# A change to a kernel

A Trainium2 kernel in raw Bass. Each change is traced through the code before it is run; then its result is given, and at the end why.

## The inputs

From the reference program:

~~~python
kernel_name = 'mk_perceiver_d2_seqx_r2_3d34b5'
~~~

The reference program's inputs, by name, type and shape:

~~~text
x: float32 [8, 64, 512]
ctx_1024: float32 [8, 1601, 512]
L0_xattn_q_w: float32 [512, 512]
L0_xattn_q_b: float32 [512]
L0_xattn_k_w: float32 [512, 512]
L0_xattn_k_b: float32 [512]
L0_xattn_v_w: float32 [512, 512]
L0_xattn_v_b: float32 [512]
L0_xattn_o_w: float32 [512, 512]
L0_xattn_o_b: float32 [512]
L0_attn_Wq: float32 [512, 1024]
L0_attn_Wk: float32 [512, 1024]
L0_attn_Wv: float32 [512, 1024]
L0_attn_Wo: float32 [1024, 512]
L0_attn_bo: float32 [512]
L0_ffn_w_gate: float32 [1408, 512]
L0_ffn_w_up: float32 [1408, 512]
L0_ffn_w_down: float32 [512, 1408]
L1_xattn_Wq: float32 [512, 512]
L1_xattn_bq: float32 [512]
L1_xattn_Wk: float32 [512, 512]
L1_xattn_bk: float32 [512]
L1_xattn_Wv: float32 [512, 512]
L1_xattn_bv: float32 [512]
L1_xattn_Wo: float32 [512, 512]
L1_xattn_bo: float32 [512]
L1_xattn_rel_k_table: float32 [65, 32]
L1_xattn_rel_v_table: float32 [65, 32]
L1_attn_ln1_g: float32 [512]
L1_attn_ln1_b: float32 [512]
L1_attn_ln2_g: float32 [512]
L1_attn_ln2_b: float32 [512]
L1_attn_time_decay: float32 [512]
L1_attn_time_first: float32 [512]
L1_attn_time_mix_k: float32 [512]
L1_attn_time_mix_v: float32 [512]
L1_attn_time_mix_r: float32 [512]
L1_attn_att_Wk: float32 [512, 512]
L1_attn_att_Wv: float32 [512, 512]
L1_attn_att_Wr: float32 [512, 512]
L1_attn_att_Wo: float32 [512, 512]
L1_attn_cm_k: float32 [512]
L1_attn_cm_r: float32 [512]
L1_attn_ffn_Wk: float32 [2048, 512]
L1_attn_ffn_Wr: float32 [512, 512]
L1_attn_ffn_Wv: float32 [512, 2048]
L1_ffn_Win: float32 [512, 64]
L1_ffn_bin_: float32 [64]
L1_ffn_W1: float32 [64, 16]
L1_ffn_b1: float32 [64, 16]
L1_ffn_W2: float32 [64, 16]
L1_ffn_b2: float32 [64]
L1_ffn_Wout: float32 [64, 512]
L1_ffn_bout: float32 [512]
~~~

## The kernel

This version passes the check below. Parts that the changes do not touch are left out, as marked.

~~~python
from contextlib import ExitStack
import numpy as np
import concourse.bass as bass
from concourse import mybir
from concourse.alu_op_type import AluOpType as ALU
ACT = mybir.ActivationFunctionType
AX = mybir.AxisListType
F32 = mybir.dt.float32
F32R = mybir.dt.float32r
U32 = mybir.dt.uint32
P = 128
B, SQ, D = 8, 64, 512
SK = 1601
TOK = B * SQ
NT = TOK // P
KC = D // P
# ... lines 17 to 21 left out
HID = 4 * D
HC = HID // P
# ... lines 24 to 26 left out
    def __init__(self, eng, sem, base=0):
        self.eng, self.sem, self.n, self.base = eng, sem, 0, base
# ... lines 29 to 36 left out
class Region:
    def __init__(self, nc, at):
        self.nc, self.at, self.placed = nc, -(-at // 32) * 32, {}
    def tensor(self, name, shape, dt=F32):
        t = self.nc.alloc_sbuf_tensor_at(name, shape, dt, offset=self.at)
        self.placed[name] = (self.at, shape)
        self.at += -(-4 * int(np.prod(shape[1:])) // 32) * 32
        return t
    def rounded(self, name):
        at, shape = self.placed[name]
        return self.nc.alloc_sbuf_tensor_at(name + "_r", shape, F32R, offset=at)
# ... lines 48 to 67 left out
    def vector(self, dve, ch, src, dst):
        for t in range(NT):
            self.moments(ch, t, src)
        for t in range(NT):
            self.apply(dve, t, src, dst)
# ... lines 73 to 78 left out
    def tensor(self, pe, t, bank, src, ident):
        pe.wait_ge(self.tile_ready, t + 1)
        for c in range(KC):
            last = self.nc.tensor.transpose(bank[:, c * P:(c + 1) * P], src[:, t, c * P:(c + 1) * P], ident)
        last.then_inc(self.transposed, 1)
# ... lines 84 to 86 left out
def linear_to_tokens(nc, bank, xt, t, w, n0, n1, chunks=KC):
    for c in range(chunks):
        last = nc.tensor.matmul(bank[:, 0:n1 - n0], xt[:, c, t * P:(t + 1) * P], w[:, c, n0:n1],
                                start=(c == 0), stop=(c == chunks - 1))
    return last
def linear_to_features(nc, bank, w, g, xt, chunks=KC):
# ... lines 93 to 95 left out
def local_projections(nc, sem, s):
    with ExitStack() as ctx:
# ... lines 98 to 106 left out
        kv_ps, kv_out, q_ps, q_out = sem("kv_ps"), sem("kv_out"), sem("q_ps"), sem("q_out")
# ... lines 108 to 110 left out
        bank = s.bank
# ... lines 112 to 211 left out
def small_attention(nc, sem, s, name, dh, scale, mask, w_out, out_bias, prefetch, at, nm, pt_at=None, beside=None):
    with ExitStack() as ctx:
# ... lines 214 to 224 left out
        s_ps, s_free, shifted, exped, p_ready = (sem(name + n) for n in ("s_ps", "s_free", "shifted", "exped", "p_ready"))
        pt_ps, pt_out, o_ps, o_out, y_ps, x_done = (sem(name + n) for n in ("pt_ps", "pt_out", "o_ps", "o_out", "y_ps", "x_done"))
        xb_ready, dv = sem(name + "xb_ready"), sem(name + "dve_step")
        bank = s.bank
# ... lines 229 to 353 left out
def split_product(nc, bank, parts, chunks=KC):
    (w_hi, w_lo), (x_hi, x_lo) = parts
# ... lines 356 to 361 left out
def self_projections(nc, sem, s, nm):
    with ExitStack() as ctx:
        bq_zero = sem("bq1_zero")
        names = "k_ps k_out q_ps q_out v_ps v_out xt_hi xt_lo k_hi k_lo q_hi q_lo v_hi v_lo"
        S = {n: sem("b3_" + n) for n in names.split()}
        bank = s.bank
# ... lines 368 to 405 left out
        def _(act):
            def rounded(n, g):
                nc.scalar.copy(hi[n][:, :, group(g)], whole[n][:, :, group(g)]).then_inc(S[n + "_hi"], 1)
# ... lines 409 to 461 left out
        self.divided, self.rounded, self.done = (sem(name + "_" + n) for n in ("divided", "rounded", "done"))
# ... lines 463 to 498 left out
    def vector(self, dve, ch, count):
        for n in range(self.started, min(self.started + count, self.CHUNKS)):
            if n % (self.CHUNKS // 2) == 0:
                dve.wait_ge(self.s.loaded["wg" if n == 0 else "wu"], 16)
            self.fp4.divide(dve, ch, n, self.chunk(n))
            self.started = n + 1
            for k in range(self.CHUNKS):
                if k >= self.BY_POOL and (k + 2 == n or (n == self.CHUNKS - 1 and k + 2 > n)):
                    self.fp4.join(dve, self.nc.vector, k, self.chunk(k))
# ... lines 508 to 512 left out
def fp4_layer(nc, sem, s, nm, after):
# ... lines 514 to 531 left out
    bank = s.bank
# ... lines 533 to 539 left out
    flat = lambda w: w[:].rearrange("p r n -> p (r n)")
# ... lines 541 to 562 left out
    with nc.Block() as block:
# ... lines 564 to 632 left out
        def _(pe):
# ... lines 634 to 641 left out
            for kind, k in ORDER:
# ... lines 643 to 645 left out
                elif kind == "gu":
# ... lines 647 to 651 left out
                    linear_to_tokens(nc, bank(2 + k % 2), s.XT, t, wgT, a, b).then_inc(g_ps, 1)
                    linear_to_tokens(nc, bank(4 + k % 2), s.XT, t, wuT, a, b).then_inc(u_ps, 1)
                else:
# ... lines 655 to 657 left out
                    linear_to_tokens(nc, bank(6 + k % 2), hT, k, wdT, 0, D, IC).then_inc(y_ps, 1)
# ... lines 659 to 688 left out
VISITS_OF = [range(p * NCH, (p + 1) * NCH) for p in range(B + 1)]
UNITS = [[u for q in VISITS_OF[p] for u in units_of_visit(q)] for p in range(B + 1)]
ORDER = [u for units in UNITS for u in units]
NUMBER = {u: n for n, u in enumerate(ORDER)}
def on_dve(unit):
    kind, q, b, c, j = unit
    return kind == "k" and (c == 0 or (b == B - 1 and c == 1))
# ... lines 696 to 700 left out
def period(p):
    slots = 2 * len(UNITS[p])
    at = [[] for _ in range(slots + 8)]
    put = lambda slot, item: at[min(slot, slots + 7)].append(item)
    if p == B - 1:
        turns, lag, scored, spread = (lambda j: 16 + j // 2), 1, (21, 22, 24, 25, 27, 28, slots, slots), 31
    elif p == B:
# ... lines 708 to 710 left out
    if p >= 1:
        for kt in range(P_GROUPS):
            put(max(turns(2 * kt + 1) + lag, 2 * kt + 4 if p == B else 0), ("p", kt))
# ... lines 714 to 721 left out
        out += sorted(at[slot], key=lambda item: "ptrs".index(item[0]))
        if slot < slots:
            out.append(("u", slot))
    if p >= 1:
# ... lines 726 to 732 stand in the diff
    m = Region(nc, s.after_base)
    wv_hi, wv_lo = m.tensor("wv_hi", [P, KC, D], F32R), m.tensor("wv_lo", [P, KC, D], F32R)
    ctx_raw = [m.tensor(f"ctx_raw{r}", [P, KC, (FIRST_EVEN, CH)[r]]) for r in range(2)]
    ctx_hi = [m.tensor(f"ctx_hi{r}", [P, KC, (FIRST_EVEN, CH)[r]], F32R) for r in range(2)]
    ctx_lo = [m.rounded(f"ctx_raw{r}") for r in range(2)]
    K = [m.tensor(f"K{r}", [P, KC, (FIRST_EVEN, CH, CH)[r]]) for r in range(3)]
# ... lines 739 to 749 stand in the diff
    sel = m.tensor("sel", [PAIRS, OCT, P])
    relk, relv = m.tensor("relk", [P, SKEW]), m.tensor("relv", [EDGE, 2 * DH])
    kbias = m.tensor("kbias", [P, KC])
    one = m.tensor("one", [P, 1])
# ... lines 754 to 758 left out
    t6 = Region(nc, s.b6_free)
    rel_out = [t6.tensor(f"rel_out{r}", [P, OCT, 4, SKEW]) for r in range(2)]
    tv_last, bq = t6.tensor("tv_last", [P, DH]), t6.tensor("bq", [P, KC])
    zeros = t6.tensor("zeros", [P, PAIRS * SQ])
    assert s.late_end <= e_at <= s.b6_at and t6.at <= e_at + 4 * PAIRS * SK
    wk = Region(nc, s.xn_at)
# ... lines 765 to 774 stand in the diff
    o_all = bank(BANK_O)[:, 0:KC * SQ]
    def wait_copied(eng, unit):
        if unit[0] == "v":
            eng.wait_ge(S["v_out"], V_NTH[unit])
        elif on_dve(unit):
# ... lines 780 to 788 left out
    def wait_k_free(eng, b, c):
        if c == NCH - 1:
            eng.wait_ge(S["s_ps"], len(S_JOBS) * b + 4)
        elif b >= 1:
            eng.wait_ge(S["s_ps"], len(S_JOBS) * (b - 1) + (2, 8, 6)[c])
    def load_ctx(sp, q):
        b, c, _ = VISITS[q]
        r = q % 2
        if q >= 2:
            wait_projected(sp, q - 2)
# ... lines 799 to 804 stand in the diff
        sp.wait_ge(rel_stored[b % 2], 16 * (b // 2 + 1))
        for p in range(PAIRS):
            at = rel_scr[b, p]
            skewed = bass.AP(at.tensor, at.offset + SQ - 1, [[SQ * SKEW, 2], [SKEW - 1, SQ], [1, EDGE]])
            sp.dma_start(corr[:, p, :], skewed).then_inc(corr_loaded, 16)
    def exchange_near(sp, b):
        for o in range(OCT):
            sp.wait_ge(S["exped"], PAIRS * b + 4 * o + 4)
            if b >= 1 and o == 0:
                sp.wait_ge(S["near_loaded"], 16 * PAIRS * b)
            sp.dma_start(p_scr[4 * o:4 * o + 4, :, SQ:SKEW].rearrange("a p k -> p a k"),
                         E[:, 4 * o:4 * o + 4, 0:EDGE]).then_inc(S["e_stored"], 16)
        sp.wait_ge(S["e_stored"], 32 * (b + 1))
        if b >= 1:
            sp.wait_ge(S["t_ps"], T_GROUPS * b)
        for p in range(PAIRS):
            at = p_scr[p]
            skewed = bass.AP(at.tensor, at.offset + 1, [[SQ * SKEW, 2], [SKEW + 1, SQ], [1, EDGE]])
            sp.dma_start(near[:, p, :], skewed).then_inc(S["near_loaded"], 16)
    with nc.Block() as block:
        @block.sync
        def _(sp):
            load_ctx(sp, 0)
            load_ctx(sp, 1)
            sp.dma_start(bq[:], s.dram["b3q"]).then_inc(S["l_small"], 16)
            sp.dma_start(kbias[:], s.dram["b3k"]).then_inc(S["l_small"], 16)
            sp.dma_start(vbias[:], s.dram["b3v"].partition_broadcast(P)).then_inc(S["l_small"], 16)
            sp.dma_start(relk[:], s.dram["relk"]).then_inc(S["l_small"], 16)
            sp.dma_start(relv[:], s.dram["relv"]).then_inc(S["l_small"], 16)
            sp.dma_start(tv_last[:], s.dram["relv_last"].partition_broadcast(P)).then_inc(S["l_small"], 16)
            sp.dma_start(sel[:], s.dram["sel"]).then_inc(S["l_small"], 16)
# ... lines 836 to 853 stand in the diff
                        load_corr(sp, p + 1)
            for q in range(len(VISITS) - 2, len(VISITS)):
                wait_projected(sp, q)
            for n in ("w3o", "b3o", "vecs", "awk", "awv", "awr", "awo", "fwr"):
                src = s.dram[n].partition_broadcast(P) if n == "b3o" else s.dram[n]
                sp.dma_start(s.late[n][:], src).then_inc(s.loaded[n], 16)
        @block.gpsimd
        def _(pool):
            nc.gpsimd.memset(one[:], 1.0).then_inc(S["one_set"], 1)
            nc.gpsimd.memset(zeros[:], 0.0).then_inc(S["zeroed"], 1)
            pool.wait_ge(S["one_set"], 1)
            for q in range(len(VISITS)):
# ... lines 866 to 869 left out
                nc.gpsimd.tensor_tensor(ctx_hi[r][:, :, 0:n], ctx_raw[r][:, :, 0:n],
                                        one[:].unsqueeze(1).broadcast_to([P, KC, n]), ALU.mult).then_inc(S["split_hi"], 1)
                pool.wait_ge(S["split_hi"], q + 1)
                nc.gpsimd.tensor_tensor(ctx_lo[r][:, :, 0:n], ctx_raw[r][:, :, 0:n], ctx_hi[r][:, :, 0:n].bitcast(F32),
                                        ALU.subtract).then_inc(S["split_lo"], 1)
        @block.tensor
        def _(pe):
# ... lines 877 to 882 left out
            def half_unit(unit, second):
                kind, q, b, c, j = unit
                n, r = NUMBER[unit], q % 2
                dst = bank(4 + n % 2)
                if not second:
# ... lines 888 to 892 left out
                    if q == 0:
                        pe.wait_ge(S["v_lo"], 1)
                        if kind == "k":
                            pe.wait_ge(S["k_lo"], KC)
# ... lines 897 to 908 left out
                if second:
                    last.then_inc(S[kind + "_ps"], 1)
# ... lines 911 to 924 left out
            def scores(b, job):
# ... lines 926 to 930 left out
                if b == 0 and job == 0:
                    pe.wait_ge(S["rel_out_act"], 2 * B)
                    pe.wait_ge(S["rel_out_dve"], 2 * B)
                else:
                    pe.wait_ge(S["s_out"], 4 * (b * len(S_JOBS) + job))
# ... lines 936 to 940 left out
                last.then_inc(S["s_ps"], 1)
            def turn(b, j):
                last_batch = b == B - 1
                dst = bank((BANK_T, 0, 1)[j % 3] if last_batch else BANK_T)
                if j == 0:
                    pe.wait_ge(S["r_out"], 2 * b)
                    if last_batch:
                        pe.wait_ge(S["s_out"], 4 * B * len(S_JOBS))
                else:
                    pe.wait_ge(S["et_out"], T_GROUPS * b + max(j - 2 if last_batch else j, 0))
                kt, o = divmod(j, 2)
                if kt < KT_TILES:
                    k0, n = keys_of_tile(kt)
                    pe.wait_ge(S["exped"], PAIRS * b + 4 * o + 4)
                    src = lambda p: E[:, p, k0:k0 + n]
                else:
                    n = EDGE
                    pe.wait_ge(S["near_loaded"], 16 * PAIRS * (b + 1))
                    src = lambda p: near[:, p, :]
                for r in range(4):
                    last = nc.tensor.transpose(dst[0:n, r * P:(r + 1) * P], src(4 * o + r), s.ident[:])
                last.then_inc(S["t_ps"], 1)
            def weigh(b, kt):
                pe.wait_ge(S["et_out"], T_GROUPS * b + 2 * kt + 2)
                if kt == 0:
                    pe.wait_ge(S["normed"], b)
# ... lines 967 to 979 left out
                last.then_inc(S["pv_done"], 1)
            def spread_inverse(b, step):
                if step == 0:
                    pe.wait_ge(S["et_out"], T_GROUPS * (b + 1))
                    pe.wait_ge(S["inverted"], b + 1)
                    last = nc.tensor.transpose(bank(BANK_T)[0:PAIRS, 0:P], inverse[:], s.ident[:])
                else:
                    pe.wait_ge(S["r_out"], 2 * b + 1)
# ... lines 988 to 990 left out
                last.then_inc(S["r_ps"], 1)
            for p, ba, items in PERIODS:
                for kind, k in items:
                    if kind == "u":
                        half_unit(UNITS[p][k // 2], k % 2)
                        if p == 0 and k % 2 and k // 2 < B:
                            relative(k // 2)
                    elif kind == "s":
                        scores(p, k)
                    elif kind == "t":
                        turn(ba, k)
                    elif kind == "p":
                        weigh(ba, k)
                    elif kind == "r":
                        spread_inverse(ba, k)
        @block.scalar
        def _(act):
# ... lines 1008 to 1015 left out
            for g in range(KC):
                nc.scalar.copy(wk_hi[:, g], raw_k[:, g]).then_inc(S["k_hi"], 1)
# ... lines 1018 to 1025 left out
            def relative_copy(b):
# ... lines 1027 to 1029 left out
                for r in range(2):
                    nc.scalar.copy(rel_out[b % 2][:, :, r, :],
                                   bank(r)[:, 0:OCT * SKEW].rearrange("p (o k) -> p o k", o=OCT)).then_inc(S["rel_out_act"], 1)
            def turned(b, j):
                kt = j // 2
                n = EDGE if kt == KT_TILES else keys_of_tile(kt)[1]
                src = bank((BANK_T, 0, 1)[j % 3] if b == B - 1 else BANK_T)
# ... lines 1037 to 1042 stand in the diff
                if b >= 1:
                    act.wait_ge(S["inverted"], b)
                for p in range(PAIRS):
                    nc.scalar.activation(E[:, p, :], E[:, p, :], ACT.Exp, scale=scale, bias=peak[:, p:p + 1],
                                         accum_out=total[:, p:p + 1]).then_inc(S["exped"], 1)
            def inverse_copy(b, step):
                act.wait_ge(S["r_ps"], 2 * b + step + 1)
                if step == 0:
                    nc.scalar.copy(inverse_rows[:], bank(BANK_T)[0:PAIRS, 0:P]).then_inc(S["r_out"], 1)
                else:
# ... lines 1053 to 1060 stand in the diff
                            k_copy(unit)
                        if p == 0 and k // 2 < B:
                            relative_copy(k // 2)
                    elif kind == "t":
                        turned(ba, k)
                    elif kind == "s" and k == len(S_JOBS) - 1:
                        exponentials(p)
                    elif kind == "r":
                        inverse_copy(ba, k)
        @block.vector
        def _(dve):
# ... lines 1072 to 1076 left out
            v.tensor_tensor(wv_lo[:], raw_v[:], wv_hi[:].bitcast(F32), ALU.subtract).then_inc(S["v_lo"], 1)
# ... lines 1078 to 1082 left out
            ch.add(v.tensor_tensor(relk[:, 0:SKEW - 1], relk[:, 0:SKEW - 1],
                                   relk[:, SKEW - 1:SKEW].broadcast_to([P, SKEW - 1]), ALU.subtract))
            ch.link(v.tensor_tensor(relv[:].rearrange("p (h d) -> p h d", h=2), relv[:].rearrange("p (h d) -> p h d", h=2),
                                    over(tv_last[0:EDGE, 0:DH], 1, 2), ALU.subtract))
            dve.wait_ge(S["bias_ready"], KC)
            v.memset(relk[:, SKEW - 1:SKEW], 0.0).then_inc(S["relk_ready"], 1)
            for g in range(KC):
                dve.wait_ge(S["k_hi"], g + 1)
                v.tensor_tensor(wk_lo[:, g], raw_k[:, g], wk_hi[:, g].bitcast(F32), ALU.subtract).then_inc(S["k_lo"], 1)
# ... lines 1092 to 1098 left out
            def v_copy(unit):
# ... lines 1100 to 1102 left out
                if at >= V_RING:
                    ob, okt = divmod(at - V_RING, KT_TILES)
                    dve.wait_ge(S["pv_done"], ob * P_GROUPS + okt + 1)
# ... lines 1106 to 1114 left out
            def score_copies(b, job):
                c, o = S_JOBS[job]
                k0, n = keys_of_chunk(c)
                dve.wait_ge(S["s_ps"], b * len(S_JOBS) + job + 1)
                if b >= 1:
                    dve.wait_ge(S["t_ps"], T_GROUPS * (b - 1) + 2 * (tiles_of_chunk(c)[-1] + 1))
                if c == 0:
                    dve.wait_ge(corr_loaded, 16 * PAIRS * (b + 1))
                    dve.wait_ge(S["e_stored"], 32 * b)
                    first = s.PS[:, 0:4, 0:EDGE]
                    v.tensor_tensor(first, first, corr[:, 4 * o:4 * o + 4, :], ALU.add).then_inc(S["corrected"], 1)
                    dve.wait_ge(S["corrected"], OCT * b + o + 1)
                if b == 0 and job == 0:
                    for r in range(2):
                        dve.wait_ge(rel_stored[r], 16 * (B // 2))
                    dve.wait_ge(S["p_zeroed"], 16)
                    dve.wait_ge(S["k_lo"], KC)
                    dve.wait_ge(S["q_out"], KC)
                for r in range(4):
                    p = 4 * o + r
                    v.tensor_scalar(E[:, p, k0:k0 + n], bank(r)[:, 0:n], 1.0, None, ALU.mult, ALU.max,
                                    accum_out=tops[:, p, c:c + 1]).then_inc(S["s_out"], 1)
                if job == len(S_JOBS) - 1:
                    dve.wait_ge(S["s_out"], 4 * (b + 1) * len(S_JOBS))
                    ch.link(v.tensor_reduce(peak[:], tops[:], AX.X, ALU.max))
                    v.tensor_scalar(peak[:], peak[:], -scale, None, ALU.mult).then_inc(S["peaked"], 1)
            def invert(b):
                dve.wait_ge(S["exped"], PAIRS * (b + 1))
                if b >= 1:
                    dve.wait_ge(S["r_ps"], 2 * b - 1)
                v.reciprocal(inverse[:], total[:]).then_inc(S["inverted"], 1)
# ... lines 1146 to 1155 stand in the diff
                            v_copy(unit)
                        elif on_dve(unit):
                            k_copy(unit)
                        if p == 0 and k // 2 < B:
                            relative_copy(k // 2)
                    elif kind == "s":
                        score_copies(p, k)
                    elif kind == "t" and k == 6:
                        invert(ba)
                    elif kind == "norm":
                        normalise(ba)
def late_weights(nc, s):
    m = Region(nc, s.after_base)
    s.x0, s.vecs, s.fwr = m.tensor("x0", [P, NT, D]), m.tensor("vecs", [P, len(VECS), KC]), m.tensor("fwr", [P, KC, D])
    s.after_x0 = m.at
    s.aw = {n: m.tensor(n, [P, KC, D]) for n in ("awk", "awv", "awr", "awo")}
    s.after_aw = m.at
    s.w3o, s.b3o = m.tensor("w3o", [P, KC, D]), m.tensor("b3o", [P, D])
    s.late = {"w3o": s.w3o, "b3o": s.b3o, "vecs": s.vecs, "fwr": s.fwr, **s.aw}
    s.late_end = m.at
    s.b8 = Region(nc, nc.sbuf_usable_end // 32 * 32 - 4 * HC * KC * P)
    s.fwk_at = s.b8.at
    s.fwk = s.b8.tensor("fwk", [P, HC, KC, P])
def cross_output(nc, sem, s, nm, nm2):
    wo, bo = s.w3o, s.b3o
    dv = sem("b8_dve_step")
    y_ps, x_done, xb = (sem("b8_" + n) for n in ("y_ps", "x_done", "xb"))
    bank = s.bank
# ... lines 1184 to 1190 stand in the diff
            for t in range(NT):
                linear_to_tokens(nc, bank(4 + t), s.YT, t, wo, 0, D).then_inc(y_ps, 1)
        @block.gpsimd
        def _(pool):
            pool.wait_ge(s.loaded["b3o"], 16)
# ... lines 1196 to 1218 left out
VECS = ("ln1_g", "ln1_b", "mix_k", "mix_v", "mix_r", "first", "decay", "ln2_g", "ln2_b", "cm_k", "cm_r")
# ... lines 1220 to 1222 left out
class Turned:
    def __init__(self, nc, sem, s, name, vec, gain, bias):
        self.nc, self.s, self.gain, self.bias = nc, s, vec(gain), vec(bias)
        self.turned, self.ready, self.diff = (sem(name + n) for n in ("turned", "ready", "diff"))
    def tensor(self, pe, nm):
        s = self.s
        pe.wait_ge(nm.tile_ready, NT)
        for c in range(KC):
            for t in range(NT):
                last = self.nc.tensor.transpose(s.bank(c)[:, t * P:(t + 1) * P], s.XN[:, t, c * P:(c + 1) * P], s.ident[:])
            last.then_inc(self.turned, 1)
    def scalar(self, act, xa):
        for c in range(KC):
            act.wait_ge(self.turned, c + 1)
            self.nc.scalar.activation(xa[:, c, :, 1:], self.s.bank(c).rearrange("p (b q) -> p b q", b=B), ACT.Identity,
                                      bias=self.bias[:, c:c + 1], scale=self.gain[:, c:c + 1]).then_inc(self.ready, 1)
    def pool(self, pool, xa, diff):
        self.nc.gpsimd.memset(xa[:, :, :, 0:1], 0.0).then_inc(self.diff, 1)
        pool.wait_ge(self.diff, 1)
        for c in range(KC):
            pool.wait_ge(self.ready, c + 1)
            self.nc.gpsimd.tensor_tensor(diff[:, c], xa[:, c, :, 1:], xa[:, c, :, 0:SQ], ALU.subtract).then_inc(self.diff, 1)
    def vector(self, dve, xa, diff, mixes, mixed):
        for mix, out in mixes:
            for c in range(KC):
                dve.wait_ge(self.diff, c + 2)
                self.nc.vector.scalar_tensor_tensor(out[:, c], diff[:, c], mix[:, c:c + 1], xa[:, c, :, 0:SQ],
                                                    ALU.mult, ALU.add).then_inc(mixed, 1)
def time_mix(nc, sem, s, nm, after):
    m = Region(nc, s.after_aw)
    vec = lambda n: s.vecs[:, VECS.index(n), :]
# ... lines 1254 to 1256 left out
    xa, diff = padded("xa"), batched("diff")
    xk, xv, xr = batched("xk"), batched("xv"), batched("xr")
    kp, vp, gate, top, fade = padded("kp"), padded("vp"), batched("gate"), padded("top"), padded("fade")
# ... lines 1260 to 1267 left out
    tr = Turned(nc, sem, s, "b9_", vec, "ln1_g", "ln1_b")
    names = ("mixed k_ps v_ps r_ps k_in v_in gate_in pads dve_step decay_exp top_done a_dve a_pool "
             "exps num_pool out_done gated y_ps x_done").split()
    S = {n: sem("b9_" + n) for n in names}
    bank = s.bank
    row = lambda ap: ap.rearrange("p b q -> p (b q)")
    with nc.Block() as block:
        @block.tensor
        def _(pe):
# ... lines 1277 to 1287 left out
            for t in range(NT):
                pe.wait_ge(S["v_in"], KC)
                linear_to_tokens(nc, bank(t), gate[:].rearrange("p c b q -> p c (b q)"), t, w["awo"], 0, D).then_inc(S["y_ps"], 1)
        @block.scalar
        def _(act):
            act.wait_ge(s.loaded["vecs"], 16)
            nc.scalar.activation(wneg[:], vec("decay"), ACT.Exp).then_inc(S["decay_exp"], 1)
            tr.scalar(act, xa)
            split = lambda b: b.rearrange("p (b q) -> p b q", b=B)
            for o in range(KC):
                act.wait_ge(S["k_ps"], o + 1)
                nc.scalar.copy(kp[:, o, :, 1:], split(bank(4 + o))).then_inc(S["k_in"], 1)
            for o in range(KC):
# ... lines 1301 to 1305 left out
                nc.scalar.copy(vp[:, o, :, 1:], split(bank(o))).then_inc(S["v_in"], 1)
            for o in range(KC):
                act.wait_ge(S["r_ps"], o + 1)
                nc.scalar.activation(gate[:, o], split(bank(4 + o)), ACT.Sigmoid).then_inc(S["gate_in"], 1)
        @block.gpsimd
        def _(pool):
# ... lines 1312 to 1314 left out
            for o in range(KC):
                pool.wait_ge(S["top_done"], 2 * o + 2)
                nc.gpsimd.tensor_tensor(p1[:, o], top[:, o, :, 0:SQ], p_now[:, o % 2], ALU.subtract).then_inc(S["a_pool"], 1)
                nc.gpsimd.tensor_tensor(p4[:, o, :, 1:], kp[:, o, :, 1:], top[:, o, :, 1:], ALU.subtract).then_inc(S["a_pool"], 1)
            for o in range(KC):
                pool.wait_ge(S["exps"], 4 * o + 4)
                pool.wait_ge(S["v_in"], o + 1)
                nc.gpsimd.tensor_tensor(row(top[:, o]), row(p4[:, o]), row(vp[:, o]), ALU.mult).then_inc(S["num_pool"], 1)
                nc.gpsimd.tensor_tensor(out_now[:, o, :, 1:], p2[:, o], vp[:, o, :, 1:], ALU.mult).then_inc(S["num_pool"], 1)
            for o in range(KC):
                pool.wait_ge(S["gate_in"], o + 1)
                pool.wait_ge(S["out_done"], o + 1)
                nc.gpsimd.tensor_tensor(gate[:, o], num[:, o], gate[:, o], ALU.mult).then_inc(S["gated"], 1)
# ... lines 1328 to 1330 left out
        def _(dve):
            ch = Chain(dve, S["dve_step"])
            v = nc.vector
            dve.wait_ge(s.loaded["vecs"], 16)
            dve.wait_ge(S["decay_exp"], 1)
            ch.link(v.tensor_scalar(wneg[:], wneg[:], -1.0, None, ALU.mult))
            for o in range(KC):
                ch.add(v.tensor_copy(row(fade[:, o]), wneg[:, o:o + 1].broadcast_to([P, B * PADDED])))
            ch.sync()
            ch.link(v.memset(fade[:, :, :, 0:1], RESET))
            tr.vector(dve, xa, diff, ((vec("mix_k"), xk), (vec("mix_v"), xv), (vec("mix_r"), xr)), S["mixed"])
            dve.wait_ge(S["pads"], 4)
            def exponents(o):
# ... lines 1344 to 1348 left out
                first, past, now = vec("first")[:, o:o + 1], top[:, o, :, 0:SQ], top[:, o, :, 1:]
# ... lines 1350 to 1352 left out
                v.scalar_tensor_tensor(p2[:, o], k, first, p_now[:, o % 2], ALU.add, ALU.subtract).then_inc(S["a_dve"], 1)
                v.scalar_tensor_tensor(p3[:, o, :, 1:], past, wneg[:, o:o + 1], now, ALU.add, ALU.subtract).then_inc(S["a_dve"], 1)
            def sums(o):
                dve.wait_ge(S["exps"], 4 * o + 4)
                dve.wait_ge(S["a_pool"], 2 * (2 + o % 2) + 2)
                ch.link(v.tensor_tensor_scan(row(sum_1[:, o]), row(p3[:, o]), row(p4[:, o]), 0.0, ALU.mult, ALU.add))
                ch.add(v.tensor_tensor(den[:, o % 2], p1[:, o], sum_1[:, o, :, 0:SQ], ALU.mult))
                dve.wait_ge(S["num_pool"], 2 * o + 2)
                ch.link(v.tensor_tensor_scan(row(sum_v[:, o]), row(p3[:, o]), row(top[:, o]), 0.0, ALU.mult, ALU.add))
                ch.add(v.tensor_tensor(num[:, o], p1[:, o], sum_v[:, o, :, 0:SQ], ALU.mult))
# ... lines 1363 to 1365 left out
                v.tensor_tensor(num[:, o], num[:, o], den[:, o % 2], ALU.mult).then_inc(S["out_done"], 1)
# ... lines 1367 to 1373 left out
                dve.wait_ge(S["x_done"], t + 1)
                after.moments(ch, t, s.x0)
                after.apply(dve, t, s.x0, s.XN)
def channel_mix(nc, sem, s, nm, after):
    m = Region(nc, s.after_x0)
    vec = lambda n: s.vecs[:, VECS.index(n), :]
    fwk = s.fwk
    fwk_lo, fwk_hi = s.b8.rounded("fwk"), m.tensor("fwk_hi", [P, HC, KC, P], F32R)
    grouped = lambda x: x.rearrange("p g c n -> p g (c n)")
    hidden, hidden_lo = grouped(fwk[:]), grouped(fwk_lo[:])
# ... lines 1384 to 1420 stand in the diff
                after.pool(pool, t)
# ... lines 1422 to 1430 stand in the diff
                for w, x in ((fwk_hi[:], xk_hi[:]), (fwk_hi[:], xk_lo[:]), (fwk_lo[:], xk_hi[:])):
                    for c in range(KC):
# ... lines 1433 to 1444 stand in the diff
                for x, w in ((hidden_hi, fwv_hi[:]), (hidden_hi, fwv_lo[:]), (hidden_lo, fwv_hi[:])):
                    for g in range(HC):
                        last = nc.tensor.matmul(bank(4 + t), x[:, g, t * P:(t + 1) * P], w[:, g, :], start=(k == 0), stop=(k == 3 * HC - 1))
                        k += 1
                last.then_inc(S["kv_ps"], 1)
# ... lines 1450 to 1498 stand in the diff
                    rest_of_hidden(g - 1)
            rest_of_hidden(HC - 1)
            for t in range(NT):
                out = flat(y[:])[:, t]
                dve.wait_ge(S["kv_ps"], t + 1)
                dve.wait_ge(S["gate_in"], t + 1)
                dve.wait_ge(S["x_sum"], t + 1)
                ch.link(v.tensor_tensor(out, bank(4 + t), gate[:, t, :], ALU.mult))
# ... lines 1507 to 1510 left out
def kan_layer(nc, sem, s, nm):
    HALF = KAN_I // 2
    m = Region(nc, s.after_x0)
    win, wout, bout = s.kan["win"], s.kan["wout"], s.kan["bout"]
    kan = s.kan["kan"]
    loaded = s.loaded["kan"]
    w1, b1, w2 = kan[:, 0:HALF], kan[:, HALF:2 * HALF], kan[:, 2 * HALF:3 * HALF]
    unit, inner, acc = m.tensor("unit", [P, TOK]), m.tensor("inner", [P, 3, TOK]), m.tensor("acc", [P, TOK])
    S = {n: sem("b11_" + n) for n in "u_ps unit inner acc xb y_ps x_done stored".split()}
    bank = s.bank
    with nc.Block() as block:
        @block.sync
        def _(sp):
            for t in range(NT):
                sp.wait_ge(S["x_done"], t + 1)
                sp.dma_start(s.out[:, t, :], s.X[:, t, :]).then_inc(S["stored"], 16)
            sp.wait_ge(S["stored"], 16 * NT)
        @block.gpsimd
        def _(pool):
            pool.wait_ge(loaded, 64)
# ... lines 1531 to 1533 left out
        def _(pe):
# ... lines 1535 to 1537 left out
            pe.wait_ge(loaded, 64)
# ... lines 1539 to 1554 left out
        def _(dve):
            for i in range(HALF):
                dve.wait_ge(S["inner"], i + 1)
                if i == 0:
                    nc.vector.tensor_scalar(acc[:], inner[:, 0, :], w2[:, 0:1], kan[:, 3 * HALF + 1:3 * HALF + 2],
                                            ALU.mult, ALU.add).then_inc(S["acc"], 1)
                else:
                    dve.wait_ge(S["acc"], i)
                    nc.vector.scalar_tensor_tensor(acc[:], inner[:, i % 3, :], w2[:, i:i + 1], acc[:], ALU.mult, ALU.add).then_inc(S["acc"], 1)
# ... lines 1564 to 1569 left out
def perceiver_kernel(nc, dram, out):
    s = Shared()
    s.dram, s.out = dram, out
    with ExitStack() as kept:
        sem = lambda name: kept.enter_context(nc.semaphore(name))
        s.PS = kept.enter_context(nc.psum_tensor("PS", [P, 8, D], F32))
        s.bank = lambda i: s.PS[:, i, :]
# ... lines 1577 to 1584 left out
        s.w, s.loaded = {}, {}
# ... lines 1586 to 1671 left out
def kernel(**inputs):
# ... lines 1673 to 1676 left out
    dram = {n: nc.dram_tensor("in_" + n, a.shape, mybir.dt.from_np(a.dtype), kind="ExternalInput").ap()
# ... lines 1678 to 1682 left out
~~~

## The check

Each version is built for the chip and then run in the instruction-level simulator with its race detector on. The run must end, and the outputs must be finite and agree with the reference within bounds. A version can fail by a data race, a semaphore race, a deadlock, NaN or inf, wrong values, a read of memory that it has not written, or a refusal by the build. The simulator fills memory that was never written with NaN and refuses most reads of bytes that still belong to an earlier tile. The race detector takes semaphore waits and drains, with what follows from them, as order. Queue order serves between TensorE's matmuls and transposes, except in the row-tile case below; on another engine it does not order a compute instruction's write after an earlier compute instruction's read, whatever the distance. It also counts as data races, when nothing orders them, two engines on one PSUM bank and 32-partition quadrant, reads included; two matmuls from different row tiles of one tiling mode into one bank and quadrant; and two Pool instructions in which different Q7 cores both read or both write the same 16 partitions, the cores being counted from each operand's start partition. A wait on an engine's compute instruction covers its earlier compute instructions. Most reads of SBUF or PSUM bytes last written under another tensor's name are refused, padding included.

## Change 1, to the kernel above

~~~diff
--- before.py
+++ after.py
@@ -726,7 +726,10 @@
         out += [("norm", 0)]
     return out
 PERIODS = [(p, p - 1, period(p)) for p in range(B + 1)]
+PIECES, PIECE_RING = 2 * HC, 4
+PIECES_AFTER = [range(i * PIECES // len(UNITS[0]), (i + 1) * PIECES // len(UNITS[0])) for i in range(len(UNITS[0]))]
 def cross_attention(nc, sem, s, nm):
+    s.split_scr = nc.dram_tensor("split_scr", [2, PIECES, P, D], F32, kind="Internal").ap()
     rel_scr = nc.dram_tensor("rel_scr", [B, PAIRS, P, SKEW], F32, kind="Internal").ap()
     p_scr = nc.dram_tensor("p_scr", [PAIRS, P, SKEW], F32, kind="Internal").ap()
     bank = s.bank
@@ -739,11 +742,16 @@
     K.append(K[1])
     e_at = m.at
     E = m.tensor("E", [P, PAIRS, SK])
+    et_at = m.at
     ET = m.tensor("ET", [P, ET_RING, D])
     corr = m.tensor("corr", [P, PAIRS, EDGE])
     near = m.tensor("near", [P, PAIRS, EDGE])
     qT = m.tensor("qT", [P, KC, TOK])
+    yt_at = m.at
     s.YT = m.tensor("YT", [P, KC, TOK])
+    over_et, over_yt = Region(nc, et_at), Region(nc, yt_at)
+    piece_raw = over_et.tensor("piece_raw", [P, PIECE_RING, D])
+    piece_lo, piece_hi = over_et.rounded("piece_raw"), over_yt.tensor("piece_hi", [P, PIECE_RING, D], F32R)
     vbias = m.tensor("vbias", [P, D])
     spread = m.tensor("spread", [P, OCT * P])
     inverse, inverse_rows = m.tensor("inverse", [P, PAIRS]), m.tensor("inverse_rows", [PAIRS, P])
@@ -765,10 +773,12 @@
     wk_hi, wk_lo = wk.tensor("wk_hi", [P, KC, D], F32R), wk.tensor("wk_lo", [P, KC, D], F32R)
     names = ("l_small zeroed p_zeroed one_set q_ps q_out v_hi v_lo k_hi k_lo dve_step bias_ready relk_ready "
              "split_hi split_lo k_ps v_ps k_out_act k_out_dve v_out rel_ps rel_out_act rel_out_dve "
-             "s_ps corrected s_out peaked exped t_ps et_out pv_done r_ps r_out inverted normed e_stored near_loaded").split()
+             "s_ps corrected s_out peaked exped t_ps et_out pv_done r_ps r_out inverted normed piece_hi piece_lo e_stored near_loaded").split()
     S = {n: sem("x_" + n) for n in names}
     ctx_loaded = [sem(f"x_ctx_loaded{r}") for r in range(2)]
     corr_loaded = sem("x_corr_loaded")
+    piece_loaded = [sem(f"x_piece_loaded{r}") for r in range(PIECE_RING)]
+    piece_stored = [sem(f"x_piece_stored{r}") for r in range(PIECE_RING)]
     rel_stored = [sem(f"x_rel_stored{r}") for r in range(2)]
     scale = DH ** -0.5
     BANK_T, BANK_O = 6, 7
@@ -799,6 +809,20 @@
         src = s.dram["ctx_first"][b] if c == 0 else s.dram["ctx"][b, c - 1]
         n = FIRST_EVEN if c == 0 else CH
         sp.dma_start(ctx_raw[r][:, :, 0:n], src).then_inc(ctx_loaded[r], 16)
+    def load_piece(sp, i):
+        r = i % PIECE_RING
+        if i >= PIECE_RING:
+            sp.wait_ge(piece_stored[r], 32 * (i // PIECE_RING))
+        src = s.dram["fwk"][:, i].rearrange("p c n -> p (c n)") if i < HC else s.dram["fwv"][:, i - HC]
+        sp.dma_start(piece_raw[:, r, :], src).then_inc(piece_loaded[r], 16)
+    def store_piece(sp, i):
+        r = i % PIECE_RING
+        sp.wait_ge(S["piece_hi"], i + 1)
+        sp.dma_start(s.split_scr[0, i], piece_hi[:, r, :].bitcast(F32)).then_inc(piece_stored[r], 16)
+        sp.wait_ge(S["piece_lo"], i + 1)
+        sp.dma_start(s.split_scr[1, i], piece_lo[:, r, :].bitcast(F32)).then_inc(piece_stored[r], 16)
+        if i + PIECE_RING < PIECES:
+            load_piece(sp, i + PIECE_RING)
     def load_corr(sp, b):
         if b >= 1:
             sp.wait_ge(S["corrected"], OCT * b)
@@ -836,18 +860,31 @@
             sp.wait_ge(S["zeroed"], 1)
             sp.dma_start(p_scr[:, :, 0:SQ].rearrange("a p k -> p a k"),
                          zeros[:].rearrange("p (a k) -> p a k", k=SQ)).then_inc(S["p_zeroed"], 16)
+            for i in range(PIECE_RING):
+                load_piece(sp, i)
             for b in range(B):
                 sp.wait_ge(S["rel_out_act"], 2 * (b + 1))
                 sp.wait_ge(S["rel_out_dve"], 2 * (b + 1))
                 sp.dma_start(rel_scr[b].rearrange("a p k -> p a k"),
                              rel_out[b % 2][:].rearrange("p o r k -> p (o r) k")).then_inc(rel_stored[b % 2], 16)
+                for i in PIECES_AFTER[b]:
+                    store_piece(sp, i)
             load_corr(sp, 0)
             sp.wait_ge(S["p_zeroed"], 16)
+            stored = PIECES_AFTER[B - 1][-1] + 1
             for p, ba, items in PERIODS:
                 for c in range(NCH):
                     q = p * NCH + c
                     if 2 <= q:
                         load_ctx(sp, q)
+                    if p == 0 and c >= 2:
+                        for i in range(stored, stored + 7):
+                            store_piece(sp, i)
+                        stored += 7
+                    if p == 1 and c < 2:
+                        for i in range(stored, (stored + PIECES) // 2 if c == 0 else PIECES):
+                            store_piece(sp, i)
+                        stored = (stored + PIECES) // 2
                     if ba >= 0 and c == {B - 1: 3, B: 2}.get(p, 1):
                         exchange_near(sp, ba)
                     if c == 3 and p + 1 < B:
@@ -1037,6 +1074,9 @@
                 act.wait_ge(S["t_ps"], T_GROUPS * b + j + 1)
                 if b * P_GROUPS + kt >= 2:
                     act.wait_ge(S["pv_done"], b * P_GROUPS + kt - 1)
+                elif j == 0:
+                    for r in range(PIECE_RING):
+                        act.wait_ge(piece_stored[r], 32 * (PIECES // PIECE_RING))
                 nc.scalar.copy(ET[0:n, j % ET_RING, :], src[0:n, :]).then_inc(S["et_out"], 1)
             def exponentials(b):
                 act.wait_ge(S["peaked"], b + 1)
@@ -1053,8 +1093,15 @@
                     if b >= 1:
                         act.wait_ge(S["normed"], b)
                     nc.scalar.copy(spread[:], bank(BANK_T)[:, 0:OCT * P]).then_inc(S["r_out"], 1)
+            def piece_round(i):
+                r = i % PIECE_RING
+                act.wait_ge(piece_loaded[r], 16 * (i // PIECE_RING + 1))
+                nc.scalar.copy(piece_hi[:, r, :], piece_raw[:, r, :]).then_inc(S["piece_hi"], 1)
             for p, ba, items in PERIODS:
                 for kind, k in items:
+                    if p == 0 and kind == "u" and k % 2:
+                        for i in PIECES_AFTER[k // 2]:
+                            piece_round(i)
                     if kind == "u" and k % 2:
                         unit = UNITS[p][k // 2]
                         if unit[0] == "k" and not on_dve(unit):
@@ -1146,10 +1193,21 @@
             def normalise(b):
                 dve.wait_ge(S["r_out"], 2 * (b + 1))
                 dve.wait_ge(S["pv_done"], P_GROUPS * (b + 1))
+                if b == 0:
+                    for r in range(PIECE_RING):
+                        dve.wait_ge(piece_stored[r], 32 * (PIECES // PIECE_RING))
                 v.tensor_tensor(s.YT[:, :, b * SQ:(b + 1) * SQ], o_all.rearrange("p (g q) -> p g q", g=KC),
                                 spread[:].rearrange("p (g q) -> p g q", g=KC), ALU.mult).then_inc(S["normed"], 1)
+            def piece_rest(i):
+                r = i % PIECE_RING
+                dve.wait_ge(S["piece_hi"], i + 1)
+                v.tensor_tensor(piece_lo[:, r, :], piece_raw[:, r, :], piece_hi[:, r, :].bitcast(F32),
+                                ALU.subtract).then_inc(S["piece_lo"], 1)
             for p, ba, items in PERIODS:
                 for kind, k in items:
+                    if p == 0 and kind == "u" and k % 2:
+                        for i in PIECES_AFTER[k // 2]:
+                            piece_rest(i)
                     if kind == "u" and k % 2:
                         unit = UNITS[p][k // 2]
                         if unit[0] == "v":
@@ -1184,7 +1242,8 @@
     with nc.Block() as block:
         @block.sync
         def _(sp):
-            sp.dma_start(s.fwk[:], s.dram["fwk"]).then_inc(s.loaded["fwk"], 16)
+            sp.dma_start(s.fwk[:].rearrange("p g c n -> p g (c n)"),
+                         s.split_scr[1, 0:HC].rearrange("g p n -> p g n")).then_inc(s.loaded["fwk"], 16)
         @block.tensor
         def _(pe):
             pe.wait_ge(s.loaded["w3o"], 16)
@@ -1384,37 +1443,36 @@
     hidden_hi = grouped(fwk_hi[:])
     fwv, fwv_hi = m.tensor("fwv", [P, HC, D]), m.tensor("fwv_hi", [P, HC, D], F32R)
     fwv_lo = m.rounded("fwv")
+    GROUP = HC // 4
     xa, diff = m.tensor("xa2", [P, KC, B, PADDED]), m.tensor("diff2", [P, KC, B, SQ])
     xr, gate = m.tensor("xr2", [P, KC, B, SQ]), m.tensor("gate2", [P, NT, D])
     over = Region(nc, s.xn_at)
     xk, xk_hi = over.tensor("xk2", [P, KC, B, SQ]), over.tensor("xk2_hi", [P, KC, B, SQ], F32R)
     xk_lo = over.rounded("xk2")
-    y, one = xr, m.tensor("one2", [P, 1])
+    y = xr
     s.kan = {n: m.tensor(n, shape) for n, shape in (("win", [P, KC, P]), ("wout", [P, D]), ("kan", [P, 3 * KAN_I // 2 + 2]), ("bout", [P, D]))}
     assert m.at <= s.fwk_at, m.at - s.fwk_at
     tr = Turned(nc, sem, s, "b10_", vec, "ln2_g", "ln2_b")
-    S = {n: sem("b10_" + n) for n in ("l_v mixed k_hi k_lo x_hi x_lo h_ps relu squared h_hi h_lo one v_split r_ps gate_in kv_ps "
+    S = {n: sem("b10_" + n) for n in ("mixed mixed_r x_hi x_lo h_ps relu squared h_hi h_lo r_ps gate_in kv_ps "
                                       "x_sum x_done dve_step").split()}
+    l_k, l_v_hi, l_v_lo = [sem(f"b10_l_k{j}") for j in range(4)], sem("b10_l_v_hi"), sem("b10_l_v_lo")
     bank = s.bank
     flat = lambda x: x.rearrange("p c b q -> p c (b q)")
     AHEAD = 4
     with nc.Block() as block:
         @block.sync
         def _(sp):
-            sp.dma_start(fwv[:], s.dram["fwv"]).then_inc(S["l_v"], 16)
+            for j in range(4):
+                gs = slice(j * GROUP, (j + 1) * GROUP)
+                sp.dma_start(hidden_hi[:, gs].bitcast(F32), s.split_scr[0, gs].rearrange("g p n -> p g n")).then_inc(l_k[j], 16)
+            sp.dma_start(fwv_hi[:].bitcast(F32), s.split_scr[0, HC:PIECES].rearrange("g p n -> p g n")).then_inc(l_v_hi, 16)
+            sp.dma_start(fwv[:], s.split_scr[1, HC:PIECES].rearrange("g p n -> p g n")).then_inc(l_v_lo, 16)
             for n, t in s.kan.items():
                 src = s.dram[n].partition_broadcast(P) if n == "bout" else s.dram[n]
                 sp.dma_start(t[:], src).then_inc(s.loaded["kan"], 16)
         @block.gpsimd
         def _(pool):
-            nc.gpsimd.memset(one[:], 1.0).then_inc(S["one"], 1)
             tr.pool(pool, xa, diff)
-            pool.wait_ge(S["one"], 1)
-            pool.wait_ge(S["l_v"], 16)
-            for g in range(HC):
-                nc.gpsimd.tensor_tensor(fwv_hi[:, g], fwv[:, g], one[:].broadcast_to([P, D]), ALU.mult).then_inc(S["v_split"], 1)
-                pool.wait_ge(S["v_split"], 2 * g + 1)
-                nc.gpsimd.tensor_tensor(fwv_lo[:, g], fwv[:, g], fwv_hi[:, g].bitcast(F32), ALU.subtract).then_inc(S["v_split"], 1)
             for t in range(NT):
                 nc.gpsimd.tensor_tensor(s.X[:, t, :], s.X[:, t, :], s.x0[:, t, :], ALU.add).then_inc(S["x_sum"], 1)
             for t in range(NT):
@@ -1422,9 +1480,15 @@
         @block.tensor
         def _(pe):
             tr.tensor(pe, nm)
+            pe.wait_ge(s.loaded["fwr"], 16)
+            pe.wait_ge(S["mixed_r"], KC)
+            pe.wait_ge(tr.ready, KC)
+            for t in range(NT):
+                linear_to_tokens(nc, bank(t), flat(xr[:]), t, s.fwr, 0, D).then_inc(S["r_ps"], 1)
+            pe.wait_ge(s.loaded["fwk"], 16)
             pe.wait_ge(S["x_lo"], KC)
             for g in range(HC):
-                pe.wait_ge(S["k_lo"], g + 1)
+                pe.wait_ge(l_k[g // GROUP], 16)
                 if g >= 4:
                     pe.wait_ge(S["relu"], g - 3)
                 k = 0
@@ -1433,12 +1497,8 @@
                         last = nc.tensor.matmul(bank(4 + g % 4), w[:, g, c, :], flat(x)[:, c], start=(k == 0), stop=(k == 3 * KC - 1))
                         k += 1
                 last.then_inc(S["h_ps"], 1)
-            pe.wait_ge(s.loaded["fwr"], 16)
-            pe.wait_ge(S["mixed"], 2 * KC)
-            pe.wait_ge(tr.ready, KC)
-            for t in range(NT):
-                linear_to_tokens(nc, bank(t), flat(xr[:]), t, s.fwr, 0, D).then_inc(S["r_ps"], 1)
-            pe.wait_ge(S["v_split"], 2 * HC)
+            pe.wait_ge(l_v_hi, 16)
+            pe.wait_ge(l_v_lo, 16)
             pe.wait_ge(S["h_lo"], HC)
             for t in range(NT):
                 k = 0
@@ -1450,49 +1510,35 @@
         @block.scalar
         def _(act):
             tr.scalar(act, xa)
-            act.wait_ge(s.loaded["fwk"], 16)
-            def key_weights(g):
-                nc.scalar.copy(fwk_hi[:, g], fwk[:, g]).then_inc(S["k_hi"], 1)
             def round_hidden(g):
                 act.wait_ge(S["squared"], g + 1)
                 nc.scalar.copy(hidden_hi[:, g], hidden[:, g]).then_inc(S["h_hi"], 1)
-            for g in range(AHEAD):
-                key_weights(g)
             for c in range(KC):
                 act.wait_ge(S["mixed"], c + 1)
                 nc.scalar.copy(xk_hi[:, c], xk[:, c]).then_inc(S["x_hi"], 1)
+            for t in range(NT):
+                act.wait_ge(S["r_ps"], t + 1)
+                nc.scalar.activation(gate[:, t, :], bank(t), ACT.Sigmoid).then_inc(S["gate_in"], 1)
             for g in range(HC):
-                if g + AHEAD < HC:
-                    key_weights(g + AHEAD)
                 act.wait_ge(S["h_ps"], g + 1)
                 nc.scalar.activation(hidden[:, g], bank(4 + g % 4), ACT.Relu).then_inc(S["relu"], 1)
                 if g >= 1:
                     round_hidden(g - 1)
             round_hidden(HC - 1)
-            for t in range(NT):
-                act.wait_ge(S["r_ps"], t + 1)
-                nc.scalar.activation(gate[:, t, :], bank(t), ACT.Sigmoid).then_inc(S["gate_in"], 1)
         @block.vector
         def _(dve):
             ch = Chain(dve, S["dve_step"])
             v = nc.vector
-            def key_weights(g):
-                dve.wait_ge(S["k_hi"], g + 1)
-                v.tensor_tensor(fwk_lo[:, g], fwk[:, g], fwk_hi[:, g].bitcast(F32), ALU.subtract).then_inc(S["k_lo"], 1)
             def rest_of_hidden(g):
                 dve.wait_ge(S["h_hi"], g + 1)
                 v.tensor_tensor(hidden_lo[:, g], hidden[:, g], hidden_hi[:, g].bitcast(F32), ALU.subtract).then_inc(S["h_lo"], 1)
             dve.wait_ge(tr.turned, KC)
+            tr.vector(dve, xa, diff, ((vec("cm_r"), xr),), S["mixed_r"])
             tr.vector(dve, xa, diff, ((vec("cm_k"), xk),), S["mixed"])
-            for g in range(AHEAD):
-                key_weights(g)
             for c in range(KC):
                 dve.wait_ge(S["x_hi"], c + 1)
                 v.tensor_tensor(xk_lo[:, c], xk[:, c], xk_hi[:, c].bitcast(F32), ALU.subtract).then_inc(S["x_lo"], 1)
-            tr.vector(dve, xa, diff, ((vec("cm_r"), xr),), S["mixed"])
             for g in range(HC):
-                if g + AHEAD < HC:
-                    key_weights(g + AHEAD)
                 dve.wait_ge(S["relu"], g + 1)
                 v.tensor_tensor(hidden[:, g], hidden[:, g], hidden[:, g], ALU.mult).then_inc(S["squared"], 1)
                 if g >= 1:
~~~

### Trace

**Step 1. Inventory, in diff order.**
- Constants: `PIECES = 32`, `PIECE_RING = 4`, `PIECES_AFTER`, and the DRAM scratch `split_scr [2, 32, 128, 512]`.
- `piece_raw`/`piece_lo` go over `ET`, and `piece_hi` over `YT`.
- Semaphores: `piece_hi`, `piece_lo`, four `piece_loaded`, four `piece_stored`.
- SP gains `load_piece` and `store_piece`, called after each `rel_out` store and in periods 0 and 1.
- ACT gains `piece_round` and a wait before the first `ET` copy.
- DVE gains `piece_rest` and a wait before the first `YT` write.
- `cross_output` fills `s.fwk` from `split_scr[1, 0:HC]`.
- `channel_mix` loses its on-chip split. DMAs fill `fwk_hi`, `fwv_hi` and `fwv`; new semaphores are `l_k`, `l_v_hi`, `l_v_lo`, `mixed_r`. The r product moves ahead of the hidden product.

**Step 2. Sizes of the overlays.** `piece_raw` is 4*512*4 = 8192 bytes per partition. `ET` is `ET_RING` rows of 2048 bytes. The definition of `ET_RING` is left out, but the wait `pv_done >= b*P_GROUPS + kt - 1` keeps two pairs of turns live, which fits a ring of 4. `piece_hi` is 8192 bytes and `YT` is 4*512*4 = 8192, so it ends where `YT` ends. `t6.at <= e_at + 4 * PAIRS * SK` keeps the `t6` tensors below `ET`.

**Step 3. Ring counts.** Piece 0 loads without a wait, and ACT waits `piece_loaded[0] >= 16`. Both stores add 16 to `piece_stored[0]`, and piece 4 loads at 32*(4//4) = 32. Piece 16 waits 128, and piece 28 waits 224. The last total is 8*32 = 256, equal to `32 * (PIECES // PIECE_RING)`. Two stores do share one semaphore in flight, but each wait asks for the full total of everything issued on it. The Trainium skill's DMA page warns about partial counts; none is used here.

**Step 4. Hazards in one slot.** Could ACT overwrite `piece_hi` while DVE still reads it? `piece_round(i+4)` follows `piece_loaded`, that load follows `piece_stored`, and the store of the low part follows `piece_lo >= i+1`, which DVE posts after its read. The in-place subtraction starts after `piece_hi >= i+1`, so the ACT read is over. Names also agree here: the load writes `piece_raw`, both engines read `piece_raw`, DVE writes `piece_lo`, and the store reads `piece_lo`.

**Step 5. Can SP deadlock?** The body of `units_of_visit` is left out. Sixteen k units plus 13 v units, taken as 29, fit the printed constants. `PIECES_AFTER[7]` is then range(7, 8), giving `stored = 8` with loads issued through piece 11.
- Period 0, c=2: `load_ctx(2)` needs visit 0, about unit 7, whose pieces are loaded. Stores 8..14 follow, needing unit 13 of visit 1, whose context is already loaded.
- c=3: stores 15..21 need about unit 19, in visit 2. Loads reach piece 25. `load_corr(1)` then waits for `corrected >= 2`. The chunk 3 K slot is `K[1]`, so `wait_k_free` demands four score jobs before that copy. ACT first needs piece 26 at unit 24, later than those jobs if k units lead the visit.
- Period 1, c=0: range(22, 27), loads through 30.
- c=1: `load_ctx(5)` needs visit 3 projected; unit 28 needs the copies two units back, at piece 28. Then range(27, 32) loads 31 and stores the rest.

No cycle appears. The exact slots of the score jobs are left out, so that much rests on the inference above.

**Step 6. Handing back `ET` and `YT`.** At b=0, j=0, `kt` is 0, so the `elif` runs and waits for 256 on all four slots before the first `ET` copy. Later copies follow in ACT's program after that wait. `normalise(0)` has the same waits before the first `YT` write. Both overlays are released before reuse.

**Step 7. DRAM scratch.** The first read of `split_scr` is in `cross_output`, a later Block. ACT and DVE both waited for all stores in the earlier Block. The shapes match: `[HC, P, D]` rearranged to `[P, HC, D]` against `[P, HC, KC*P]`.

**Step 8. PE in `channel_mix`.** The r product writes banks 0..3 after `tr.ready >= KC`, so ACT has finished reading the turned data. `mixed_r >= 4` covers `xr`. ACT waits `r_ps` for the gates and does not need `h_ps` for that, so the new order does not stall. The hidden product uses banks 4..7, with `relu >= g - 3` from g=4: at g=4 it waits 1, at g=15 it waits 12. `kv` reuses banks 4..7 after `h_lo >= 16`, which follows every relu. For k, PE waits `s.loaded["fwk"] >= 16`, and `l_k[0]` for g=0..3 through `l_k[3]` for g=12..15. Timing of these operands is ordered.

**Step 9. Who writes each operand, under which name?** The three products are `(fwk_hi, xk_hi)`, `(fwk_hi, xk_lo)`, `(fwk_lo, xk_hi)`.
- `fwk_hi`: the DMA writes `hidden_hi[:, gs].bitcast(F32)`, and `hidden_hi = grouped(fwk_hi[:])`. It is the same tensor, so the name agrees.
- `xk_hi` and `xk_lo`: ACT and DVE write them under those names.
- `fwk_lo`: it is `s.b8.rounded("fwk")`, and `rounded` makes a separate tensor, `alloc_sbuf_tensor_at(name + "_r", shape, F32R, offset=at)`, named `fwk_r`. Its writer was the DVE `key_weights` line, `v.tensor_tensor(fwk_lo[:, g], fwk[:, g], ...)`, which the diff removes. The only remaining writer before the matmul is `sp.dma_start(s.fwk[:].rearrange("p g c n -> p g (c n)"), ...)`, under the name `fwk`.

Does anything write `fwk_r` earlier? `hidden_lo` is a view of it, but `rest_of_hidden(0)` waits for `h_hi`, which follows `relu` and the g=0 matmuls. So at g=0, c=0 of the third product (k = 8), PE reads bytes of `fwk_r` last written as `fwk`. The check refuses exactly that read.

**Step 10. Second instance.** `fwv_lo = m.rounded("fwv")` is `fwv_r`. The removed Pool loop wrote it. Now `sp.dma_start(fwv[:], s.split_scr[1, HC:PIECES]...)` writes it as `fwv`, and the kv product reads `fwv_lo[:]`. The fault is the same, only later. The values would be right in both cases; the name is what is wrong.

**Step 11. Remaining places.** `one2` and its `one` semaphore leave together with their wait. `v_split`, `k_hi`, `k_lo` and `l_v` have no printed waiter left. ACT writing relu into `hidden[:, g]` follows `h_ps`, after the last read of that group of `fwk_lo`. The number of live semaphores cannot be formed from the printed lines.

**Step 12. Forecast.** The split pipeline in cross attention looks ordered and finite. The fault met first, on any schedule, should be the hidden product's read of `fwk_lo` (`fwk_r`), whose bytes the DMA wrote as `fwk`; `fwv_lo` would follow. A build refusal over unseen limits, or a stall over unseen score slots, ranks well below.

Verdict before the run: it reads memory that it has not written, or goes out of bounds (chance of passing: 4 in 100).

### Result

The version read memory that it had not written, or went out of bounds.

~~~text
RuntimeError: Attempt to read data for sbuf tensor fwk_r_14303 (id: 154) accessed memory that's potentially conflicting with
  - fwk_2178 (line 41, 
~~~

## Trying a fix

Step 9 found this fault: the refused `fwk_r_14303` is `fwk_lo`, the conflicting `fwk_2178` is `s.fwk`, the DMA's destination; the message is cut after that. Step 10 names `fwv_lo` as the twin. Both DMAs must write under the rounded names, with `fwk_lo` allocated before `cross_output`.

~~~diff
--- before.py
+++ after.py
@@ -1235,4 +1235,5 @@
     s.fwk_at = s.b8.at
     s.fwk = s.b8.tensor("fwk", [P, HC, KC, P])
+    s.fwk_lo = s.b8.rounded("fwk")
 def cross_output(nc, sem, s, nm, nm2):
     wo, bo = s.w3o, s.b3o
@@ -1243,5 +1244,5 @@
         @block.sync
         def _(sp):
-            sp.dma_start(s.fwk[:].rearrange("p g c n -> p g (c n)"),
+            sp.dma_start(s.fwk_lo[:].rearrange("p g c n -> p g (c n)").bitcast(F32),
                          s.split_scr[1, 0:HC].rearrange("g p n -> p g n")).then_inc(s.loaded["fwk"], 16)
         @block.tensor
@@ -1438,5 +1439,5 @@
     vec = lambda n: s.vecs[:, VECS.index(n), :]
     fwk = s.fwk
-    fwk_lo, fwk_hi = s.b8.rounded("fwk"), m.tensor("fwk_hi", [P, HC, KC, P], F32R)
+    fwk_lo, fwk_hi = s.fwk_lo, m.tensor("fwk_hi", [P, HC, KC, P], F32R)
     grouped = lambda x: x.rearrange("p g c n -> p g (c n)")
     hidden, hidden_lo = grouped(fwk[:]), grouped(fwk_lo[:])
@@ -1467,5 +1468,5 @@
                 sp.dma_start(hidden_hi[:, gs].bitcast(F32), s.split_scr[0, gs].rearrange("g p n -> p g n")).then_inc(l_k[j], 16)
             sp.dma_start(fwv_hi[:].bitcast(F32), s.split_scr[0, HC:PIECES].rearrange("g p n -> p g n")).then_inc(l_v_hi, 16)
-            sp.dma_start(fwv[:], s.split_scr[1, HC:PIECES].rearrange("g p n -> p g n")).then_inc(l_v_lo, 16)
+            sp.dma_start(fwv_lo[:].bitcast(F32), s.split_scr[1, HC:PIECES].rearrange("g p n -> p g n")).then_inc(l_v_lo, 16)
             for n, t in s.kan.items():
                 src = s.dram[n].partition_broadcast(P) if n == "bout" else s.dram[n]
~~~

Each low half is now written and read under one name: `fwk_r` for the keys, `fwv_r` for the values. The hidden activations still pass from `fwk` to `fwk_r` through ACT and DVE writes. Addresses, sizes, semaphores and waits stay as they were, and the `bitcast(F32)` form matches the high halves' DMAs. The remaining risk is a later race or wrong value that the stop hid; the printed order shows none. Chance of passing: 87 in 100.

The patched version passed the check.

The run confirms that the four hunks together pass; the patched version was not run on a chip. The patch only quiets the check: destination bytes, transfers and waits are as before, and no order or overlap is given up. The `fwv_lo` hunk mends the second place, but no run tested it alone. The "must" written before the run is too strong: `fwk_lo` could also be allocated inside `cross_output`, ahead of its DMA.

## Why change 1 failed

The rule is the check's: most reads of SBUF or PSUM bytes last written under another tensor's name are refused, and PE's read of `fwk_lo` here is one of them. In the passing kernel the removed DVE line rewrote each group under the rounded name before PE read it, and the Pool loop did so for the values.

Only the checker objects. PE waits for `s.loaded["fwk"]` at 16, and the Trainium skill's DMA page says the full 16 means the data has landed.

The trace in hindsight. The forecast of the trace was right. Step 9 decided it, by asking which instruction still writes the rounded name once `key_weights` is gone. Step 5 rests on the left-out `units_of_visit` and on unseen score slots, and step 2 on the unseen `ET_RING`. The patched version's pass answers both doubts for the simulator, since it keeps that pipeline unchanged, and also the semaphore count left open in step 11.

To carry over. When a change removes or replaces a writer of bytes that two tensor names share, check for each later read that the last write of those bytes went through the name that is read, since the removed instruction may have been that name's only earlier writer.
